# Moving the in-place block sums of each node-tile pair from the GpSimd program to the Vector program in the fast-matmul pipeline of the SAGE layers

A Trainium2 kernel in raw Bass, reviewed for correctness before it was run.

## The reference

~~~python
import numpy as np
import jax
import jax.numpy as jnp
def _softmax(x, axis=-1):
    return jax.nn.softmax(x, axis=axis)
def _gelu(x):
    return jax.nn.gelu(x, approximate=True)
def _silu(x):
    return jax.nn.silu(x)
def _sigmoid(x):
    return jax.nn.sigmoid(x)
def _layernorm(x, axis=-1, eps=1e-05):
    m = jnp.mean(x, axis=axis, keepdims=True)
    v = jnp.var(x, axis=axis, keepdims=True)
    return (x - m) / jnp.sqrt(v + eps)
def _scatter_add(tgt, idx, src, axis=0):
    return tgt.at[idx].add(src)
def _segment_sum(src, seg, n):
    return jax.ops.segment_sum(src, seg, n)
kernel_name = 'mk_gnn_ffn_d2_gnn_r8_7cca6f'
def setup_inputs(seed: int=0):
    np.random.seed(seed)
    _w = jnp.asarray
    def _rec_inputs():
        import jax
        import jax.numpy as jnp
        _gk = jax.random.key(seed)
        x = -0.0003747 + 1 * jax.random.normal(jax.random.fold_in(_gk, 1), (1250, 1024), jnp.float32)
        _s = jax.random.randint(jax.random.fold_in(_gk, 2), (10000,), 0, 1250, jnp.int32)
        _d = jax.random.randint(jax.random.fold_in(_gk, 3), (10000,), 0, 1250, jnp.int32)
        _loop = jnp.arange(1250, dtype=jnp.int32)
        src = jnp.concatenate([_s, _d, _loop])
        dst = jnp.concatenate([_d, _s, _loop])
        _o = jnp.argsort(dst, stable=True)
        src = src[_o]
        dst = dst[_o]
        return (x, src, dst)
    x, src, dst = _rec_inputs()
    def _L0_gnn_setup():
        import jax, jax.numpy as jnp
        import numpy as np
        N_DIAS = 64
        L = 60
        N = N_DIAS * L
        E = N_DIAS * L * (L - 1)
        D = 1024
        H = 512
        K = 4
        def _build_edges():
            idx = np.arange(L)
            src = np.repeat(idx, L)
            dst = np.tile(idx, L)
            m = src != dst
            src, dst = (src[m], dst[m])
            offs = (np.arange(N_DIAS) * L)[:, None]
            row = (src[None, :] + offs).reshape(-1)
            col = (dst[None, :] + offs).reshape(-1)
            return (row.astype(np.int32), col.astype(np.int32))
        key = jax.random.key(seed)
        k0, k1, k2 = jax.random.split(key, 3)
        row, col = _build_edges()
        return {'emotions_feat': jax.random.normal(k0, (N, D), jnp.float32), 'W1': jax.random.normal(k1, (D, H), jnp.float32) * 0.02, 'b1': jnp.zeros((H,), jnp.float32), 'Wg': jax.random.normal(k2, (K, 2 * H, 1), jnp.float32) * 0.02, 'bg': jnp.zeros((K, 1), jnp.float32), 'row': jnp.asarray(row), 'col': jnp.asarray(col)}
    _L0_gnn_all = _L0_gnn_setup()
    _L0_gnn_in = {k: v for k, v in _L0_gnn_all.items() if k in ('W1', 'b1', 'Wg', 'bg')}
    del _L0_gnn_all
    def _L0_ffn_setup():
        import jax, jax.numpy as jnp
        import numpy as np
        B, C, D, O = (4, 512, 1024, 1024)
        PROJ = 256
        RANKS = [1, 2, 4, 8]
        E = len(RANKS)
        CLAMP_MAX = float(np.log(1.0 / 0.01))
        def _l2norm(v, axis):
            return v / jnp.maximum(jnp.linalg.norm(v, axis=axis, keepdims=True), 1e-12)
        key = jax.random.key(seed)
        ks = jax.random.split(key, 16)
        inp = {'x': jax.random.normal(ks[0], (B, C, D), dtype=jnp.float32), 'W': jax.random.normal(ks[1], (O, D), dtype=jnp.float32) / np.sqrt(D), 'Wp': jax.random.normal(ks[2], (PROJ, D), dtype=jnp.float32) / np.sqrt(D), 'bp': jnp.zeros((PROJ,), dtype=jnp.float32), 'sim': jax.random.normal(ks[3], (PROJ, E), dtype=jnp.float32) * 0.01, 'temp': jnp.full((1,), np.log(1.0 / 0.5), dtype=jnp.float32)}
        for i, r in enumerate(RANKS):
            inp[f'Wd{i}'] = jax.random.normal(ks[4 + 2 * i], (r, D), dtype=jnp.float32) / r
            inp[f'Wu{i}'] = jax.random.normal(ks[5 + 2 * i], (O, r), dtype=jnp.float32) * 0.01
        return inp
    _L0_ffn_all = _L0_ffn_setup()
    _L0_ffn_in = {k: v for k, v in _L0_ffn_all.items() if k in ('W', 'Wp', 'bp', 'sim', 'temp', 'Wd0', 'Wu0', 'Wd1', 'Wu1', 'Wd2', 'Wu2', 'Wd3', 'Wu3')}
    del _L0_ffn_all
    def _L1_gnn_setup():
        import jax, jax.numpy as jnp
        import numpy as np
        N_NODES = 3125
        N_EDGES = 50000
        D = 1024
        def _sage_layer(h, edge_src, edge_dst, deg_inv, W_self, W_neigh, b):
            msg = h[edge_src]
            agg = jax.ops.segment_sum(msg, edge_dst, num_segments=h.shape[0])
            mean = agg * deg_inv[:, None]
            return h @ W_self + mean @ W_neigh + b
        key = jax.random.key(seed)
        ks = jax.random.split(key, 8)
        s = 1.0 / np.sqrt(D)
        return {'x': jax.random.normal(ks[0], (N_NODES, D), dtype=jnp.float32), 'edge_src': jax.random.randint(ks[1], (N_EDGES,), 0, N_NODES, dtype=jnp.int32), 'edge_dst': jax.random.randint(ks[2], (N_EDGES,), 0, N_NODES, dtype=jnp.int32), 'W_self0': jax.random.normal(ks[3], (D, D), dtype=jnp.float32) * s, 'W_neigh0': jax.random.normal(ks[4], (D, D), dtype=jnp.float32) * s, 'b0': jnp.zeros((D,), dtype=jnp.float32), 'W_self1': jax.random.normal(ks[5], (D, D), dtype=jnp.float32) * s, 'W_neigh1': jax.random.normal(ks[6], (D, D), dtype=jnp.float32) * s, 'b1': jnp.zeros((D,), dtype=jnp.float32)}
    _L1_gnn_all = _L1_gnn_setup()
    _L1_gnn_in = {k: v for k, v in _L1_gnn_all.items() if k in ('W_self0', 'W_neigh0', 'b0', 'W_self1', 'W_neigh1', 'b1')}
    del _L1_gnn_all
    def _L1_ffn_setup():
        import jax, jax.numpy as jnp
        import numpy as np
        DIM = 1024
        NUM_EXPERTS = 8
        HIDDEN = 512
        CAP_FACTOR = 2.0
        B, S = (4, 256)
        key = jax.random.key(seed)
        ks = jax.random.split(key, 6)
        scale_r = 1.0 / np.sqrt(DIM)
        scale_1 = 1.0 / np.sqrt(DIM)
        scale_2 = 1.0 / np.sqrt(HIDDEN)
        return {'x': jax.random.normal(ks[0], (B, S, DIM), dtype=jnp.float32), 'router_w': jax.random.uniform(ks[1], (NUM_EXPERTS, DIM), jnp.float32, -scale_r, scale_r), 'w1': jax.random.uniform(ks[2], (NUM_EXPERTS, DIM, HIDDEN), jnp.float32, -scale_1, scale_1), 'b1': jax.random.uniform(ks[3], (NUM_EXPERTS, HIDDEN), jnp.float32, -scale_1, scale_1), 'w2': jax.random.uniform(ks[4], (NUM_EXPERTS, HIDDEN, DIM), jnp.float32, -scale_2, scale_2), 'b2': jax.random.uniform(ks[5], (NUM_EXPERTS, DIM), jnp.float32, -scale_2, scale_2)}
    _L1_ffn_all = _L1_ffn_setup()
    _L1_ffn_in = {k: v for k, v in _L1_ffn_all.items() if k in ('router_w', 'w1', 'b1', 'w2', 'b2')}
    del _L1_ffn_all
    return {'x': x, 'src': src, 'dst': dst, 'L0_gnn_W1': _L0_gnn_in['W1'], 'L0_gnn_b1': _L0_gnn_in['b1'], 'L0_gnn_Wg': _L0_gnn_in['Wg'], 'L0_gnn_bg': _L0_gnn_in['bg'], 'L0_ffn_W': _L0_ffn_in['W'], 'L0_ffn_Wp': _L0_ffn_in['Wp'], 'L0_ffn_bp': _L0_ffn_in['bp'], 'L0_ffn_sim': _L0_ffn_in['sim'], 'L0_ffn_temp': _L0_ffn_in['temp'], 'L0_ffn_Wd0': _L0_ffn_in['Wd0'], 'L0_ffn_Wu0': _L0_ffn_in['Wu0'], 'L0_ffn_Wd1': _L0_ffn_in['Wd1'], 'L0_ffn_Wu1': _L0_ffn_in['Wu1'], 'L0_ffn_Wd2': _L0_ffn_in['Wd2'], 'L0_ffn_Wu2': _L0_ffn_in['Wu2'], 'L0_ffn_Wd3': _L0_ffn_in['Wd3'], 'L0_ffn_Wu3': _L0_ffn_in['Wu3'], 'L1_gnn_W_self0': _L1_gnn_in['W_self0'], 'L1_gnn_W_neigh0': _L1_gnn_in['W_neigh0'], 'L1_gnn_b0': _L1_gnn_in['b0'], 'L1_gnn_W_self1': _L1_gnn_in['W_self1'], 'L1_gnn_W_neigh1': _L1_gnn_in['W_neigh1'], 'L1_gnn_b1': _L1_gnn_in['b1'], 'L1_ffn_router_w': _L1_ffn_in['router_w'], 'L1_ffn_w1': _L1_ffn_in['w1'], 'L1_ffn_b1': _L1_ffn_in['b1'], 'L1_ffn_w2': _L1_ffn_in['w2'], 'L1_ffn_b2': _L1_ffn_in['b2']}
def reference(x, src, dst, L0_gnn_W1, L0_gnn_b1, L0_gnn_Wg, L0_gnn_bg, L0_ffn_W, L0_ffn_Wp, L0_ffn_bp, L0_ffn_sim, L0_ffn_temp, L0_ffn_Wd0, L0_ffn_Wu0, L0_ffn_Wd1, L0_ffn_Wu1, L0_ffn_Wd2, L0_ffn_Wu2, L0_ffn_Wd3, L0_ffn_Wu3, L1_gnn_W_self0, L1_gnn_W_neigh0, L1_gnn_b0, L1_gnn_W_self1, L1_gnn_W_neigh1, L1_gnn_b1, L1_ffn_router_w, L1_ffn_w1, L1_ffn_b1, L1_ffn_w2, L1_ffn_b2):
    import jax
    import jax.numpy as jnp
    def _L0_gnn_ref(emotions_feat, W1, b1, Wg, bg, row, col):
        import jax, jax.numpy as jnp
        import numpy as np
        N_DIAS = 64
        L = 60
        N = N_DIAS * L
        E = N_DIAS * L * (L - 1)
        D = 1024
        H = 512
        K = 4
        def _build_edges():
            idx = np.arange(L)
            src = np.repeat(idx, L)
            dst = np.tile(idx, L)
            m = src != dst
            src, dst = (src[m], dst[m])
            offs = (np.arange(N_DIAS) * L)[:, None]
            row = (src[None, :] + offs).reshape(-1)
            col = (dst[None, :] + offs).reshape(-1)
            return (row.astype(np.int32), col.astype(np.int32))
        n = emotions_feat.shape[0]
        x1 = emotions_feat @ W1 + b1
        h = x1.shape[1]
        deg = jax.ops.segment_sum(jnp.ones_like(col, x1.dtype), col, num_segments=n)
        dis = jnp.clip(deg, 1.0) ** (-0.5)
        norm = dis[row] * dis[col]
        gnn = x1
        for k in range(Wg.shape[0]):
            Wi, Wj = (Wg[k, :h], Wg[k, h:])
            x_i = gnn[col]
            x_j = gnn[row]
            alpha = jnp.tanh(x_i @ Wi + x_j @ Wj + bg[k])
            msg = norm[:, None] * alpha * x_j
            agg = jax.ops.segment_sum(msg, col, num_segments=n)
            gnn = gnn + agg
        return jnp.concatenate([x1, gnn], axis=1)
    def _L0_ffn_ref(x, W, Wp, bp, sim, temp, Wd0, Wu0, Wd1, Wu1, Wd2, Wu2, Wd3, Wu3):
        import jax, jax.numpy as jnp
        import numpy as np
        B, C, D, O = (4, 512, 1024, 1024)
        PROJ = 256
        RANKS = [1, 2, 4, 8]
        E = len(RANKS)
        CLAMP_MAX = float(np.log(1.0 / 0.01))
        def _l2norm(v, axis):
            return v / jnp.maximum(jnp.linalg.norm(v, axis=axis, keepdims=True), 1e-12)
        base = jnp.einsum('bcd,od->bco', x, W)
        xf = x.reshape(-1, x.shape[-1])
        proj = _l2norm(xf @ Wp.T + bp, axis=1)
        simn = _l2norm(sim, axis=0)
        scale = jnp.exp(jnp.minimum(temp, CLAMP_MAX))
        logits = proj @ simn * scale
        lw = jax.nn.softmax(logits, axis=1)
        top1 = jnp.argmax(lw, axis=1)
        ret = jnp.where(jnp.arange(E)[None, :] == top1[:, None], lw, 0.0)
        ret = ret.reshape(x.shape[0], x.shape[1], E)
        downs = (Wd0, Wd1, Wd2, Wd3)
        ups = (Wu0, Wu1, Wu2, Wu3)
        l = jnp.stack([jnp.einsum('bcr,or->bco', jnp.einsum('bcd,rd->bcr', x, d), u) for d, u in zip(downs, ups)], axis=2)
        res = jnp.sum(ret[..., None] * l, axis=2)
        return base + res
    def _L1_gnn_ref(x, edge_src, edge_dst, W_self0, W_neigh0, b0, W_self1, W_neigh1, b1):
        import jax, jax.numpy as jnp
        import numpy as np
        N_NODES = 3125
        N_EDGES = 50000
        D = 1024
        def _sage_layer(h, edge_src, edge_dst, deg_inv, W_self, W_neigh, b):
            msg = h[edge_src]
            agg = jax.ops.segment_sum(msg, edge_dst, num_segments=h.shape[0])
            mean = agg * deg_inv[:, None]
            return h @ W_self + mean @ W_neigh + b
        N = x.shape[0]
        deg = jax.ops.segment_sum(jnp.ones_like(edge_dst, dtype=x.dtype), edge_dst, num_segments=N)
        deg_inv = 1.0 / jnp.maximum(deg, 1.0)
        h = jax.nn.relu(_sage_layer(x, edge_src, edge_dst, deg_inv, W_self0, W_neigh0, b0))
        out = _sage_layer(h, edge_src, edge_dst, deg_inv, W_self1, W_neigh1, b1)
        return out
    def _L1_ffn_ref(x, router_w, w1, b1, w2, b2):
        import jax, jax.numpy as jnp
        import numpy as np
        DIM = 1024
        NUM_EXPERTS = 8
        HIDDEN = 512
        CAP_FACTOR = 2.0
        B, S = (4, 256)
        Bz, Sz, Dz = x.shape
        E = router_w.shape[0]
        capacity = max(1, int(Sz * CAP_FACTOR / E) + 1)
        scores = jax.nn.softmax(jnp.einsum('bsd,ed->bse', x, router_w), axis=-1)
        scores_t = jnp.swapaxes(scores, 1, 2)
        gate_vals, sel_idx = jax.lax.top_k(scores_t, capacity)
        b_idx = jnp.arange(Bz)[:, None, None]
        tokens = x[b_idx, sel_idx]
        h = jnp.einsum('becd,edh->bech', tokens, w1) + b1[None, :, None, :]
        h = jax.nn.gelu(h, approximate=False)
        y = jnp.einsum('bech,ehd->becd', h, w2) + b2[None, :, None, :]
        gated = y * gate_vals[..., None]
        out = jnp.zeros_like(x).at[b_idx, sel_idx].add(gated)
        return out
    x = x + _L0_gnn_ref(_layernorm(x, axis=-1), L0_gnn_W1, L0_gnn_b1, L0_gnn_Wg, L0_gnn_bg, src, dst)
    x = x + _L0_ffn_ref(_layernorm(x, axis=-1)[None], L0_ffn_W, L0_ffn_Wp, L0_ffn_bp, L0_ffn_sim, L0_ffn_temp, L0_ffn_Wd0, L0_ffn_Wu0, L0_ffn_Wd1, L0_ffn_Wu1, L0_ffn_Wd2, L0_ffn_Wu2, L0_ffn_Wd3, L0_ffn_Wu3)[0]
    x = x + _L1_gnn_ref(_layernorm(x, axis=-1), src, dst, L1_gnn_W_self0, L1_gnn_W_neigh0, L1_gnn_b0, L1_gnn_W_self1, L1_gnn_W_neigh1, L1_gnn_b1)
    x = x + _L1_ffn_ref(_layernorm(x, axis=-1)[None], L1_ffn_router_w, L1_ffn_w1, L1_ffn_b1, L1_ffn_w2, L1_ffn_b2)[0]
    return x
_drawn_inputs = setup_inputs
def setup_inputs(seed=0):
    import zlib
    import numpy as np
    out = dict(_drawn_inputs(seed))
    spreads = {'L0_gnn_b1': (0.0, 0.1),
     'L0_gnn_bg': (0.0, 0.1),
     'L0_ffn_bp': (0.0, 0.8),
     'L1_gnn_b0': (0.0, 0.1),
     'L1_gnn_b1': (0.0, 0.1)}
    factors = {'L0_ffn_Wd1': 2.735,
     'L0_ffn_Wu1': 2.868,
     'L0_ffn_Wd2': 4.062,
     'L0_ffn_Wu2': 4.25,
     'L0_ffn_Wd3': 8.0,
     'L0_ffn_Wu3': 7.979,
     'L1_ffn_b1': 56.033,
     'L1_ffn_b2': 8.0}
    for name, (base, spread) in spreads.items():
        noise = np.random.default_rng([zlib.crc32(name.encode()), seed]).standard_normal(out[name].shape)
        drawn = base * np.exp(spread * noise) if base else spread * noise
        out[name] = jnp.asarray(drawn.astype(out[name].dtype))
    for name, factor in factors.items():
        out[name] = (out[name] * factor).astype(out[name].dtype)
    return out
~~~

## The kernel before

This version passed the check below.

Parts that the change does not touch are left out, as marked.

~~~python
from contextlib import ExitStack, contextmanager
import concourse.bass as bass
from concourse import mybir
from concourse.alu_op_type import AluOpType as ALU
ACT = mybir.ActivationFunctionType
F32, F16, I32 = mybir.dt.float32, mybir.dt.float16, mybir.dt.int32
AX_X = mybir.AxisListType.X
NODES, D = 1250, 1024
NT, TP = 10, 128
NP = NT * TP
CC = 512
MEANS = ((0, 3), (3, 6), (6, 10))
assert NP >= NODES + 2
P = 128
KT = D // P
H = 512
HOPS = 4
EDGES, EP = 21250, 125
NCH = EDGES // EP
assert NCH * EP == EDGES
WIN = 50
NWIN = NODES // WIN
GC, GV = 6, 2
PAIRS = NCH // 2
assert PAIRS * 2 == NCH
BATCHES = ((0, 2), (2, 4), (4, 7), (7, 10))
LOADS = ((0, 2), (2, 4), (4, 10))
HALF = 5 * TP
PROJ = 256
RANKS = (1, 2, 4, 8)
NR = sum(RANKS)
NE = 8
CAP = max(1, int(NODES * 2.0 / NE) + 1)
TAIL = 64
WT = 2 * P + TAIL
FW = CAP + CAP % 2
SLOTS = ((0, P), (P, P), (2 * P, TAIL))
assert 2 * P < CAP <= FW <= WT
GS = 1024.0
EPS = 1e-5
SA, SW = 16.0, 256.0
UNSCALE = 1.0 / (SA * SW)
PRODUCTS = (("a11", "b11"), ("s1", "t1"), ("a22", "t4"), ("s2", "t2"), ("a12", "b21"), ("s4", "b22"), ("s3", "t3"))
PARTS = ("b11", "b21", "b22", "t1", "t2", "t3", "t4")
LEFT_OF = {right: left for left, right in PRODUCTS}
PAIRS_N = 5
PASSES = 4
LAST_OF_LAYER = (2 * PAIRS_N - 1, 4 * PAIRS_N - 1)
def order_of_products():
    seq = []
    for n in range(PASSES * PAIRS_N):
        for left, right in PRODUCTS:
            if right != "t4":
                seq.append((n, right))
# ... lines 55 to 59 left out
SEQ = order_of_products()
HALF_ROUNDS = 8
DONE = {key: at + 1 for at, key in enumerate(SEQ)}
QUAD = {"b11": (0, 0), "b21": (0, 0), "t2": (0, 1), "b22": (0, 1), "t1": (1, 1), "t3": (1, 1), "t4": (1, 0)}
FINAL = ("b21", "b22", "t3", "t4")
# ... lines 65 to 72 left out
KEPT = {}
for n_, right_ in SEQ:
    if right_ in FINAL:
        own_ = own_pass(n_)
        KEPT[n_, right_] = 1 + sum(1 for n2, r2 in KEPT if own_pass(n2) == own_ and (own_ is False or r2 == right_))
class Steps:
    def __init__(self, eng, sem):
# ... lines 80 to 103 left out
STEP = 3
CUTS = 2 ** STEP - 1
BITS = 30
TOP = 6
COARSE = 2 ** TOP - 1
ROUNDS = (BITS - TOP) // STEP
assert TOP + STEP * ROUNDS == BITS
LINKS = 13
CW = WIN + 2
HALVES = ((0, 2), (1, 4))
assert NT * CW < 2048 and TP == 128 and NWIN > 2 * NT
WINDOWS = tuple(range(2 * t, 2 * t + 2) if t < 5 else range(3 * t - 5, 3 * t - 2) for t in range(NT))
assert [w for ws in WINDOWS for w in ws] == list(range(NWIN))
ROWS = ((0, 3), (3, 2), (5, 3), (8, 2))
LOGIT_MAX = 4.605170185988092
# ... lines 119 to 212 left out
def build(nc, a):
    with ExitStack() as ctx:
        group = [ctx]
        def sb(name, shape, dt):
            return group[-1].enter_context(nc.sbuf_tensor(name, shape, dt))
        def sem(name):
            return ctx.enter_context(nc.semaphore(name))
        def sem2(name):
            return [sem(f"{name}{j}") for j in range(2)]
        def dram(name, shape, dt):
            return nc.dram_tensor(name, shape, dt).ap()
        x1_d = dram("x1_d", (NP, H), F32)
        xg_d = dram("xg_d", (NP, H), F32)
        out_d = nc.dram_tensor("out", (NP, D), F32, kind="ExternalOutput").ap()
# ... lines 227 to 230 left out
        ps = ctx.enter_context(nc.psum_tensor("ps", [P, 8, 512], F32))
# ... lines 232 to 368 left out
        WPN = KT * (PROJ + NR)
# ... lines 370 to 437 left out
        half2 = cy[:, 0, :].bitcast(F16).rearrange("p (k n) -> p k n", k=4)
        ys = (cx, yb1)
        xr = ring_b[:].rearrange("p a b n -> p (a b n)").bitcast(F32).rearrange("p (j n) -> p j n", j=2)
        four = [w_[:].rearrange("p r k n -> p (r k n)").rearrange("p (b a k n) -> p b a k n", b=4, a=2, k=4) for w_ in (wa, wb)]
# ... lines 442 to 452 left out
        slots = {"a11": ring_a[:, 0], "s1": ring_a[:, 1], "s2": ring_b[:, 0], "a12": ring_b[:, 1], "s4": ring_b[:, 2],
                 "s3": ring_b[:, 3]}
        def slot(n, left):
            return slots[left] if left != "a22" else ring_c[:, n % 2]
        gC.close()
        group.pop()
# ... lines 459 to 470 left out
        COARSE_N = COARSE * NE
# ... lines 472 to 503 left out
        A, B = LN("A"), LN("B", 2, 1, nb, NT, NT)
        D_ = LN("D", 1, 1 + NT, nb + NT // 2, 2 * NT, 2 * NT, 1 - (NT - 2))
        s_B_res, s_B_st = sem2("s_B_res"), sem2("s_B_st")
        s_yl, s_aff, s_yn, s_hi, s_lo, s_sum = sem2("s_yl"), sem("s_aff"), sem("s_yn"), sem("s_hi"), sem("s_lo"), sem("s_sum")
        s_pm, s_evv, s_eva, s_gh, s_gl = (sem("s_" + n) for n in ("pm", "evv", "eva", "gh", "gl"))
        s_mm, s_mo, s_relu, s_hst, s_res, s_xr, s_add = (
# ... lines 510 to 538 left out
        TURN_B = [32 * (NT // 2 - 1) + 16, 32 * (NT // 2) + 16]
        TURN_D = [TURN_B[j] + 32 * (NT // 2) for j in range(2)]
        s_t = dict(zip([left for left, _ in PRODUCTS], (s_edges, s_w1t, s_small, s_A_st[0], s_A_st[1], s_w1f[0], s_w1f[1])))
        T_0 = dict(zip(s_t, (48, 32, 64, 16 * 6, 16 * 4, 16, 16)))
        s_st, ST_0 = s_xg + s_B_res, (80, 80, 160, 160)
# ... lines 544 to 551 left out
        PLACE = (0, 1, 1, 0)
        AT = {"a11": 0, "a12": 1, "a22": 2, "s3": 3, "s1": 4, "s2": 5, "s4": 6}
        LOWS = {"a11": 1, "a12": 1, "a22": 2, "s3": 3, "s1": 3, "s2": 4, "s4": 4}
        FIRST = {"b21": "b11", "b22": "t2", "t3": "t1"}
# ... lines 556 to 560 left out
        def tile_part(n, right):
            return 2 * (n % PAIRS_N) + QUAD[right][0], slice(512 * QUAD[right][1], 512 * QUAD[right][1] + 512)
        def evicted(eng, n, right):
            eng.wait_ge(s_eva if on_scalar(n, right) else s_evv, EVICTED[n, right])
# ... lines 565 to 607 left out
        def transposes(pe, L, i, j, hi, lo, bank=0):
            t = 2 * i + j
            pe.wait_ge(L.lo, L.m + t + 1)
            pe.wait_ge(L.ev, 2 * (L.e + t) + 2)
            for part, y_ in enumerate((hi, lo)):
                for k in range(KT):
                    ins = pe.transpose(bank16(bank + part)[:, k * P:k * P + TP], y_[:, k * P:(k + 1) * P],
                                       ident16[0:TP, 0:TP])
            ins.then_inc(L.tr, 1)
# ... lines 617 to 631 left out
        def _(g):
# ... lines 633 to 671 left out
            for h in range(2):
                rows_ = slice(h * TAIL, (h + 1) * TAIL)
                link(g.iota(io_i[rows_, 0:1], [[1, 1]], base=NODES - (CAP - 2 * P), channel_multiplier=1))
                link(g.tensor_copy(pads[rows_, 2:3], io_i[rows_, 0:1]))
# ... lines 676 to 751 left out
                            ln_a(t + 2)
                        if t in (1, 4):
                            coefficients(2 if t == 1 else 3)
                        if t == 7:
                            source_scale(1, 0, 5)
                add_x(t)
            source_scale(3, 5, NT)
            g.wait_ge(s_win, NWIN)
            for h, n in enumerate((6, 4)):
                g.wait_ge(s_A_st[h], 16 * n)
            g.sem_inc(s_hopz, 1)
            def slices(w):
                v = w.rearrange("(c p) n -> c p n", p=P)
                return lambda c: v[c] if isinstance(c, int) else v[bass.ds(c, 1)].rearrange("o p n -> (o p) n")
            def whole(w, dst, done, buf=stage, turn=None):
                convert(slices(w), KT, 1024, lambda c: tile_of(dst[:, 0], c), lambda c: tile_of(dst[:, 1], c), done, buf, turn)
            def hop_turn(r):
                if isinstance(r, int):
                    g.wait_ge(s_hlo, NT * (2 * HOPS - 1) + 2)
                else:
                    g.wait_ge(s_abc, r + 2)
                    g.sem_inc(s_tick, 1)
            g.wait_ge(s_hlo, 2 * NT + 2)
            whole(a["ffnW"], wa, s_wf, turn=hop_turn)
            WEIGHTS = [slices(a[n]) for n in ("ws0", "wn0", "ws1", "wn1")]
            def load_weights(k, r, buf):
                u, c = r % 2, r // 2
                if r >= 2:
                    g.wait_ge(s_wd, HALF_ROUNDS * k + r - 1)
                for row in range(2):
                    g.dma_start(quads(buf, u)[:, row], WEIGHTS[k](c + 4 * row).rearrange(
                        "p (o n) -> p o n", o=2)[:, :, 256 * u:256 * u + 256]).then_inc(s_wl[u], 16)
            def lows_of_blocks(k, r, buf):
                u, c, st = r % 2, r // 2, quads(buf, r % 2)
                g.wait_ge(s_wh, HALF_ROUNDS * k + r + 1)
                for right, row, o in (("b11", 0, 0), ("b21", 1, 0), ("b22", 1, 1)):
                    g.tensor_tensor(piece(k, right, 1, c, u), st[:, row, o], piece(k, right, 0, c, u), ALU.subtract)
                link(g.tensor_tensor(st[:, 0, 0], st[:, 0, 1], st[:, 0, 0], ALU.subtract))
                g.tensor_tensor(st[:, 0, 1], st[:, 1, 1], st[:, 0, 1], ALU.subtract)
                link(g.tensor_tensor(st[:, 1, 1], st[:, 1, 1], st[:, 0, 0], ALU.subtract))
                g.tensor_tensor(st[:, 1, 0], st[:, 1, 0], st[:, 1, 1], ALU.subtract).then_inc(s_wt, 1)
            def lows_of_sums(r, buf):
                u, c, st = r % 2, r // 2, quads(buf, r % 2)
                g.wait_ge(s_whs, r + 1)
                for right, row, o in (("t1", 0, 0), ("t3", 0, 1), ("t4", 1, 0), ("t2", 1, 1)):
                    ins = g.tensor_tensor(piece(0, right, 1, c, u), st[:, row, o], piece(0, right, 0, c, u), ALU.subtract)
                ins.then_inc(s_wd, 1)
            def sums(m):
                y_ = ys[m % 2]
                left, right_ = slice(0, 512), slice(512, 1024)
                g.wait_ge(s_lo, 4 * m + 2)
                link(g.tensor_tensor(y_[:, 1, right_], y_[:, 1, left], y_[:, 1, right_], ALU.add))
                g.tensor_tensor(y_[:, 1, left], y_[:, 0, left], y_[:, 1, left], ALU.subtract).then_inc(s_sum, 1)
                link(g.tensor_tensor(y_[:, 0, left], y_[:, 1, right_], y_[:, 0, left], ALU.subtract))
                g.tensor_tensor(y_[:, 0, right_], y_[:, 0, right_], y_[:, 0, left], ALU.subtract).then_inc(s_sum, 1)
            g.wait_ge(s_bcc, 1)
            for j in range(2):
                g.wait_ge(s_xg[j], 16 * (NT // 2))
            load_weights(0, 0, stage_b), load_weights(0, 1, stage_b)
            lows_of_blocks(0, 0, stage_b)
            for r in range(HALF_ROUNDS):
                if r + 1 < HALF_ROUNDS:
                    lows_of_blocks(0, r + 1, stage_b)
                lows_of_sums(r, stage_b)
                if r + 2 < HALF_ROUNDS:
                    load_weights(0, r + 2, stage_b)
            sums(0)
            def weights_in_pair(k, c):
                if 1 <= c < 4:
                    load_weights(k, 2 * c + 1, stage)
                if c < 4:
                    lows_of_blocks(k, 2 * c, stage)
                    if c < 3:
                        load_weights(k, 2 * c + 2, stage)
                    lows_of_blocks(k, 2 * c + 1, stage)
            for l in range(2):
                if l == 0:
                    g.wait_ge(B.mm, NT)
                    load_weights(1, 0, stage), load_weights(1, 1, stage)
                else:
                    load_weights(2, 0, stage), load_weights(2, 1, stage)
                    for r in range(HALF_ROUNDS):
                        lows_of_blocks(2, r, stage)
                        if r + 2 < HALF_ROUNDS:
                            load_weights(2, r + 2, stage)
                        if r == 3:
                            sums(10)
                    g.wait_ge(s_wd, HALF_ROUNDS * 3)
                    load_weights(3, 0, stage), load_weights(3, 1, stage)
                for c in range(PAIRS_N):
                    sums(10 * l + c + 1)
                    weights_in_pair(1 + 2 * l, c)
                for c in range(PAIRS_N - 1):
                    sums(10 * l + PAIRS_N + c + 1)
            def add_rest(t):
                j = t % 2
                if isinstance(t, int):
                    i = t // 2
                    g.wait_ge(s_res[j], 16 * (NT // 2 + i + 1))
                    g.wait_ge(s_xr[j], 16 * (i + 1))
                    g.tensor_tensor(cx[:, j], cx[:, j], xr[:, j], ALU.add).then_inc(s_add, 1)
            def full_d(i, j):
                t = 2 * i + j
                g.wait_ge(D_.aff, D_.r + t + 1)
                g.sem_inc(s_tick, 1)
                g.wait_ge(D_.lo, D_.m + t)
                g.sem_inc(s_tick, 1)
                g.tensor_scalar(cy[:, 0, :], cr[:, j, :], lnv[:, 1, j:j + 1], lnv[:, 2, j:j + 1],
                                ALU.mult, ALU.add).then_inc(D_.y, 1)
            def low_d(i, j):
                g.wait_ge(D_.y, D_.n + 2 * i + j + 1)
                g.sem_inc(s_tick, 1)
                ln_low(g, D_, i, j, cy, dyh[:, j, 0, :], dyh[:, j, 1, :])
            add_rest(0), add_rest(1)
            for t in range(NT - 2):
                full_d(t // 2, t % 2), low_d(t // 2, t % 2), add_rest(t + 2)
            full_d(NT // 2 - 1, 0), low_d(NT // 2 - 1, 0)
            g.wait_ge(D_.aff, D_.r + NT)
            g.wait_ge(D_.lo, D_.m + NT - 1)
            for h in range(2):
                cc = slice(512 * h, 512 * h + 512)
                g.tensor_scalar(cy[:, 0, cc], cr[:, 1, cc], lnv[:, 1, 1:2], lnv[:, 2, 1:2], ALU.mult, ALU.add).then_inc(D_.y, 1)
            g.wait_ge(s_sc, NT)
            g.sem_inc(s_tick, 1)
            link(g.tensor_scalar(tot[:], sc[:], GS, 1.0, ALU.mult, ALU.mult))
            for part in range(1, 4):
                link(g.tensor_copy(tokg[:, :, :, part], tot[:]))
                if part < 3:
                    link(g.tensor_tensor(tot[:], tot[:], tokg[:, :, :, part], ALU.subtract))
            g.sem_inc(s_tok, 1)
            def gather(i, j):
                e = 2 * i + j
                g.wait_ge(s_idx, e + 1)
                g.wait_ge(s_etr, 3 * e + 3)
                g.sem_inc(s_tick, 1)
                for c, (_, n) in enumerate(SLOTS):
                    g.indirect_dma_start(out=gx[0:n, j, c, :], out_offset=None, in_=h_d[:, :],
                                         in_offset=bass.IndirectOffsetOnAxis(ap=idx[0:n, j, c:c + 1], axis=0)).then_inc(s_gx[j][c], 16)
            def scatter(i, j):
                e = 2 * i + j
                for c in range(3):
# ... lines 893 to 909 left out
        def _(sp):
# ... lines 911 to 929 left out
            def turn(j, hi, lo, out):
                for part, y_ in enumerate((hi, lo)):
                    sp.dma_start_transpose(out[part], y_).then_inc(s_turn[j], 16)
            def turn_a(t):
                j = t % 2
# ... lines 935 to 1000 left out
            def load_pair(m):
                if m >= 2:
                    sp.wait_ge(s_lo, 4 * (m - 2) + 4)
                i = m % PAIRS_N
                for j in range(2):
                    sp.wait_ge((s_B_st if m < 10 else s_hst)[j], 16 * ((i if m in range(0, 5) or m in range(10, 15) else 4) + 1))
                    sp.dma_start(ys[m % 2][:, j, :], rows(x2_d if m < 10 else h1_d, 2 * i + j)).then_inc(s_yl[m % 2], 16)
            def turn_part(m, left):
                right = dict(PRODUCTS)[left]
                sp.wait_ge(s_lo, 4 * m + LOWS[left])
                if left == "a22" and m >= 2:
                    sp.wait_ge(s_pm, DONE[m - 2, right])
                if left != "a22" and m >= 1:
                    sp.wait_ge(s_pm, DONE[m - 1, right])
                sp.dma_start_transpose(slot(m, left), stg[:, AT[left]].rearrange("p a n -> p (a n)")).then_inc(s_t[left], 16)
            def store_self(n, right):
                t, cc = tile_part(n, right)
# ... lines 1018 to 1078 left out
            for t in range(NT):
# ... lines 1080 to 1086 left out
                if t == 5:
                    for left in ("a11", "a22", "s1", "s2"):
                        turn_part(10, left)
                    load_pair(12)
                    for left in ("a12", "s4", "s3"):
                        turn_part(10, left)
            for n in range(2 * PAIRS_N, 4 * PAIRS_N):
                pair_moves(n)
            for q_ in range(4):
                sp.wait_ge(s_st[q_], ST_0[q_] + 32 * PAIRS_N)
            def load_rest(t, j):
                sp.dma_start(cx[0:TP, j, :], rows(self_d, t)).then_inc(s_res[j], 16)
                sp.dma_start(xr[:, j, :], rows(x2_d, t)).then_inc(s_xr[j], 16)
            sp.wait_ge(s_lo, 4 * 18 + 4)
            sp.wait_ge(s_pm, DONE[19, "t3"])
            load_rest(0, 0), load_rest(1, 1)
            def store_out(i, j):
                sp.wait_ge(s_mo, NT + 2 * i + j + 1)
                sp.dma_start(rows(out_d, 2 * i + j), cr[:, j, :]).then_inc(s_N_st[j], 16)
            sp.wait_ge(s_lo, 4 * 19 + 4)
            sp.dma_start(rw[:], a["rw"].rearrange("(k p) n -> p k n", p=P)).then_inc(s_dc, 16)
            sp.dma_start(eb1[:], a["eb1"]).then_inc(s_dc, 16)
# ... lines 1109 to 1161 left out
        def _(pe):
# ... lines 1163 to 1373 left out
            def product(n, right):
                left = LEFT_OF[right]
                pe.wait_ge(s_t[left], T_0[left] + 16 * (n + 1))
                blk, acc = sets[PLACE[n // PAIRS_N]][right], ps[:, bank_of(n, right), :]
                begins = right in ("b11", "t1", "b21")
                for k in range(4):
                    for part, w_ in ((0, 0), (0, 1), (1, 0)):
                        ins = pe.matmul(acc, slot(n, left)[:, 4 * part + k, :], part_of(blk, w_)[:, k, :],
                                        start=(begins and k == 0 and part == 0 and w_ == 0), stop=(k == 3 and part == 1),
                                        skip_group_check=True)
# ... lines 1384 to 1603 left out
        def _(s):
# ... lines 1605 to 1708 left out
            def copy16(o, x_):
                return s.activation(o, x_, ACT.Copy)
            def gate_b(i, j):
                t = 2 * i + j
                s.wait_ge(s_ss, t + 2)
# ... lines 1714 to 1743 left out
            def normal(m, j):
                if m < PAIRS_N:
                    s.wait_ge(s_aff, m + 1)
                else:
                    s.wait_ge(s_yl[m % 2], 32 * (m // 2 + 1))
                s.activation(ys[m % 2][0:TP, j, :], ys[m % 2][0:TP, j, :], ACT.Identity, scale=lnc[:, m % PAIRS_N, 0, j:j + 1],
                             bias=lnc[:, m % PAIRS_N, 1, j:j + 1]).then_inc(s_yn, 1)
            def high_a(m, j):
# ... lines 1752 to 1755 left out
                if j == 0:
                    s.wait_ge(s_t["a11"], T_0["a11"] + 16 * m), s.wait_ge(s_t["a12"], T_0["a12"] + 16 * m)
                    s.activation(stg[:, 0:2, 0, :], ys[m % 2][0:TP, 0, :].rearrange("p (b n) -> p b n", b=2), ACT.Copy).then_inc(s_hi, 1)
                else:
                    s.wait_ge(s_t["a22"], T_0["a22"] + 16 * m)
                    s.activation(stg[:, 2, 0, :], ys[m % 2][0:TP, 1, 512:1024], ACT.Copy).then_inc(s_hi, 1)
            def high_s(m):
                for at_, j, two in ((3, 1, ("s3", "s1")), (5, 0, ("s2", "s4"))):
                    s.wait_ge(s_sum, 2 * m + 2 - j)
                    for left in two:
                        s.wait_ge(s_t[left], T_0[left] + 16 * m)
                    s.activation(stg[:, at_:at_ + 2, 0, :], ys[m % 2][0:TP, j, :].rearrange("p (b n) -> p b n", b=2),
                                 ACT.Copy).then_inc(s_hi, 1)
            def keep(n, right):
# ... lines 1770 to 1780 left out
            def first_ready(i, j):
                if i == 0:
                    if j == 0:
                        s.wait_ge(s_wp, 2)
                    normal(0, j), high_a(0, j)
            staged_late(lambda a_, b_, _: s.Fori(a_, b_), none, none, ln_b, [(gate_b, 0), (first_weights, 0)],
                        (none, none, first_ready, none, none))
            high_s(0)
# ... lines 1789 to 1858 left out
            def tail():
# ... lines 1860 to 1865 left out
                for h in range(2):
                    cc = slice(512 * h, 512 * h + 512)
                    s.activation(dyh[:, 1, 0, cc], cr[:, 1, cc], ACT.Identity, scale=lnv[:, 1, 1:2],
                                 bias=lnv[:, 2, 1:2]).then_inc(D_.hi, 1)
                for h in range(2):
                    kk = slice(4 * h, 4 * h + 4)
                    s.wait_ge(D_.tr, D_.e + NT + h)
                    s.activation(dyT[:, 1, 0, kk, 0:TP], bank16(HALVES[0][h]).rearrange("p (k n) -> p k n", n=P)[:, kk, 0:TP],
# ... lines 1874 to 1918 left out
        def _(v):
# ... lines 1920 to 2178 left out
            def up_weights():
# ... lines 2180 to 2183 left out
                NW = 3 * NR
# ... lines 2185 to 2227 left out
            def col(n):
                return sml[:, n:n + 1]
            def gate_b(i, j):
                t = 2 * i + j
                v.wait_ge(s_pj, t + 1)
# ... lines 2233 to 2237 left out
                for e in range(4):
                    link(v.tensor_tensor_reduce(junk[:], q[:], simn[:, e, :], 1.0, 0.0, ALU.mult, ALU.add, sm4[:, 0, e:e + 1]))
            def gate_b2(i, j):
                t = 2 * i + j
                v.wait_ge(s_nrm, t + 2)
# ... lines 2243 to 2247 left out
                v.sem_inc(s_lg, 1)
            def gate_b3(i, j):
                t = 2 * i + j
                v.wait_ge(s_ex, t + 1)
# ... lines 2252 to 2265 left out
                link(v.tensor_copy(zcat[:, j, 0:NR], zr[:, 1, 0:NR]))
                v.tensor_tensor(zcat[:, j, 2 * NR:3 * NR], zr[:, 1, 0:NR], zcat[:, j, 0:NR], ALU.subtract).then_inc(s_zc, 1)
            def copy_down(i, j):
                t = 2 * i + j
                v.wait_ge(s_zt, t + 1)
                v.tensor_copy(zT[:, 0:TP], bank16(7)[0:48, 0:TP]).then_inc(s_ztc, 1)
            def out_b(i, j):
                t = 2 * i + j
                v.wait_ge(B.mm, t + 1)
                v.wait_ge(s_B_res[j], 32 * (i + 1))
                for c in range(2):
                    ins = v.scalar_tensor_tensor(cr[:, j, c * 512:(c + 1) * 512], ps[0:TP, 2 + 2 * j + c, :], UNSCALE,
                                                 cr[:, j, c * 512:(c + 1) * 512], ALU.mult, ALU.add)
                link(ins)
                v.sem_inc(B.out, 1)
            def stats_p(m):
                v.wait_ge(s_yl[m % 2], 32 * (m // 2 + 1))
                for j in range(2):
                    for c in range(2):
                        ins = v.bn_stats(bstat[:, j, c, :], ys[m % 2][0:TP, j, c * 512:(c + 1) * 512])
                link(ins)
            def coefficients_p(m):
                v.bn_aggr(mv[:, 0, :], bstat[:, 0])
                link(v.bn_aggr(mv[:, 1, :], bstat[:, 1]))
                ve, z, z2 = lnv[:, 0, :], lnv[:, 3, :], lnv[:, 4, :]
                link(v.tensor_scalar(ve, mv[:, :, 1], EPS, None, ALU.add))
                link(v.tensor_scalar(z.bitcast(I32), ve.bitcast(I32), -0.5, float(0x5F3759DF), ALU.mult, ALU.add))
                c_ = 1.0
                for _ in range(3):
                    link(v.tensor_tensor(z2, z, z, ALU.mult))
                    link(v.tensor_tensor(z2, z2, ve, ALU.mult))
                    link(v.scalar_tensor_tensor(z, z2, -3.0 * c_ * c_, z, ALU.add, ALU.mult))
                    c_ *= -2.0 * c_ * c_
                v.tensor_scalar(lnc[:, m, 0, :], z, SA / c_, None, ALU.mult)
                v.scalar_tensor_tensor(lnc[:, m, 1, :], mv[:, :, 0], -SA / c_, z, ALU.mult, ALU.mult).then_inc(s_aff, 1)
            def low_a_p(m, j):
                v.wait_ge(s_hi, 4 * m + 1 + j)
                if j == 0:
                    v.tensor_tensor(stg[:, 0:2, 1, :], ys[m % 2][0:TP, 0, :].rearrange("p (b n) -> p b n", b=2),
                                    stg[:, 0:2, 0, :], ALU.subtract).then_inc(s_lo, 1)
                else:
                    v.tensor_tensor(stg[:, 2, 1, :], ys[m % 2][0:TP, 1, 512:1024], stg[:, 2, 0, :], ALU.subtract).then_inc(s_lo, 1)
            def low_s_p(m, j):
                at_ = 3 if j else 5
                v.wait_ge(s_hi, 4 * m + 4 - j)
                v.tensor_tensor(stg[:, at_:at_ + 2, 1, :], ys[m % 2][0:TP, j, :].rearrange("p (b n) -> p b n", b=2),
                                stg[:, at_:at_ + 2, 0, :], ALU.subtract).then_inc(s_lo, 1)
            def weight_low(k, c, u):
                st = quads(stage, u)
                v.wait_ge(s_whs, HALF_ROUNDS * k + 2 * c + u + 1)
                for right, row, o in (("t1", 0, 0), ("t3", 0, 1), ("t4", 1, 0), ("t2", 1, 1)):
                    ins = v.tensor_tensor(piece(k, right, 1, c, u), st[:, row, o], piece(k, right, 0, c, u), ALU.subtract)
                ins.then_inc(s_wd, 1)
            def evict(n, right):
                q_ = quarter(cr, right)
                j, h = QUAD[right]
                v.wait_ge(s_pm, DONE[n, right])
                own, k = own_pass(n), n // PAIRS_N
                if right in FIRST:
                    evicted(v, n, FIRST[right])
                    other = q_
                else:
                    other = bias[:, 512 * h:512 * h + 512]
                    if n == 0:
                        v.wait_ge(s_B_st[j], 16 * (NT // 2))
                        v.wait_ge(s_bias0, 32)
                    elif n == 10:
                        v.wait_ge(s_hst[j], 16 * (NT // 2))
                        v.wait_ge(s_bias1, 16)
                    else:
                        v.wait_ge(s_st[2 * j + h], ST_0[2 * j + h] + 16 * (n if n < 10 else n - 5))
                v.scalar_tensor_tensor(q_, ps[0:TP, bank_of(n, right), :], UNSCALE if own else 1.0 / SW, other,
                                       ALU.mult, ALU.add).then_inc(s_evv, 1)
            def g_low(n, right):
                t, cc = tile_part(n, right)
                v.wait_ge(s_gh, KEPT[n, right])
                v.tensor_tensor(gs[n // 10][t][:, 1, cc], quarter(cr, right), gs[n // 10][t][:, 0, cc],
                                ALU.subtract).then_inc(s_gl, 1)
            last = NT // 2 - 1
            def end_b():
                stats_p(0), coefficients_p(0)
                gate_b(last, 0), low_a_p(0, 0), gate_b2(last, 0), copy_down(last - 1, 1), gate_b3(last, 0), out_b(last - 1, 1)
                gate_b(last, 1), low_a_p(0, 1), gate_b2(last, 1), copy_down(last, 0), gate_b3(last, 1), low_s_p(0, 1)
                out_b(last, 0), copy_down(last, 1), low_s_p(0, 0), out_b(last, 1), stats_p(1), coefficients_p(1)
            staged_late(step.loop, stats_b,
                        none, none,
                        [(gate_b, 0), (low_b, -2), (gate_b2, 0), (copy_down, 1), (gate_b3, 0), (out_b, 1)],
                        (none, none, none, none, none), LINKS + 44, end_b)
            def pair(n, k, c):
                m, own = n + 1, own_pass(n)
                prep = m % 10 != 0
                stats = n + 2 < PAIRS_N
                if not own and n % PAIRS_N:
                    g_low(n - 1, "t3")
                if stats:
                    stats_p(n + 2)
                if own:
                    evict(n, "b11")
                if prep:
                    low_a_p(m, 0), low_a_p(m, 1)
                if own:
                    if c:
                        weight_low(k, c - 1, 1)
                    evict(n, "t1")
                if stats:
                    coefficients_p(n + 2)
                if n and own_pass(n - 1):
                    evict(n - 1, "t4")
                elif n % PAIRS_N:
                    g_low(n - 1, "t4")
                if prep:
                    low_s_p(m, 1)
                if own:
                    evict(n, "t2")
                if prep:
                    low_s_p(m, 0)
                evict(n, "b21"), evict(n, "b22")
                if own and c < 4:
                    weight_low(k, c, 0)
                if not own:
                    g_low(n, "b21")
                evict(n, "t3")
                if not own:
                    g_low(n, "b22")
            def mean_out(t):
                j = t % 2
                v.wait_ge(s_mm, t + 1)
                v.wait_ge(s_res[j], 16 * (t // 2 + 1))
                for c in range(2):
                    cc = slice(c * 512, (c + 1) * 512)
                    ins = v.scalar_tensor_tensor(cr[:, j, cc], ps[0:TP, 2 + 2 * j + c, :], dinv[:, t:t + 1], cr[:, j, cc],
                                                 ALU.mult, ALU.add)
                ins.then_inc(s_mo, 1)
            def two_passes(n0, k):
                for c in range(2 * PAIRS_N):
                    pair(n0 + c, k, c % PAIRS_N)
                g_low(n0 + 9, "t3"), g_low(n0 + 9, "t4")
            two_passes(0, 1)
            for t in range(NT):
                mean_out(t)
                if t < HALF_ROUNDS:
                    weight_low(2, t // 2, t % 2)
                if t == 3:
                    low_a_p(10, 0), low_a_p(10, 1)
                if t == 4:
                    low_s_p(10, 1), low_s_p(10, 0)
            two_passes(10, 3)
            def out_c(i, j):
                t = 2 * i + j
                v.wait_ge(s_mm, NT + t + 1)
                v.wait_ge(s_add, t + 1)
                if t >= 2:
                    v.wait_ge(D_.y, D_.n + t - 1)
                    v.wait_ge(D_.hi, D_.m + t - 1)
                    v.wait_ge(s_N_st[j], 16 * i)
                for c in range(2):
                    cc = slice(c * 512, (c + 1) * 512)
                    ins = v.scalar_tensor_tensor(cr[:, j, cc], ps[0:TP, 2 + 2 * j + c, :], dinv[:, t:t + 1], cx[0:TP, j, cc],
                                                 ALU.mult, ALU.add)
                link(ins)
                v.sem_inc(s_mo, 1)
            v.sem_inc(D_.out, 2)
            def col(j, n):
                return rtmp[:, j, n:n + 1]
            def logits(i, j):
                t = 2 * i + j
                v.wait_ge(D_.mm, t + 1)
                if isinstance(t, int) and t == NT - 1:
                    link(v.tensor_reduce(col(j, 16), ps[0:TP, 6 + j, 0:8], AX_X, ALU.max))
                else:
                    link(v.tensor_copy(rtmp[:, j, 0:8], ps[0:TP, 6 + j, 8:16]))
                    link(v.tensor_tensor(rtmp[:, j, 8:16], ps[0:TP, 6 + j, 0:8], rtmp[:, j, 0:8], ALU.add))
                    v.sem_inc(D_.out, 1)
                    link(v.tensor_reduce(col(j, 16), rtmp[:, j, 8:16], AX_X, ALU.max))
                link(v.tensor_scalar(col(j, 17), col(j, 16), -UNSCALE, None, ALU.mult))
                v.sem_inc(s_dl, 1)
            def scores(i, j):
                t = 2 * i + j
                v.wait_ge(s_dex, t + 1)
                link(v.tensor_reduce(col(j, 18), rtmp[:, j, 24:32], AX_X, ALU.add))
                link(v.reciprocal(col(j, 19), col(j, 18)))
                if isinstance(t, int) and t == NT - 1:
                    link(v.tensor_scalar(col(j, 20), col(j, 19), live[:, 0:1], None, ALU.mult))
                    v.tensor_scalar(sc[:, t, :], rtmp[:, j, 24:32], col(j, 20), live[:, 1:2], ALU.mult, ALU.add).then_inc(s_sc, 1)
                else:
                    v.tensor_scalar(tile_of(sc, t), rtmp[:, j, 24:32], col(j, 19), None, ALU.mult).then_inc(s_sc, 1)
            def coarse_marks(i, j):
                t = 2 * i + j
                v.wait_ge(s_sc, t + 1)
                v.sem_inc(s_tick, 1)
                v.tensor_tensor(tile_of(above, t), tile_of(sc, t).unsqueeze(1).to_broadcast([TP, COARSE, NE]),
# ... lines 2457 to 2485 left out
            def tail():
# ... lines 2487 to 2490 left out
                for h in range(2):
                    cc = slice(512 * h, 512 * h + 512)
                    v.wait_ge(D_.y, D_.n + NT + h)
                    v.wait_ge(D_.hi, D_.m + NT + h)
                    v.tensor_tensor(dyh[:, 1, 1, cc], cy[:, 0, cc], dyh[:, 1, 0, cc], ALU.subtract).then_inc(D_.lo, 1)
                for h in range(2):
                    kk = slice(4 * h, 4 * h + 4)
                    v.wait_ge(D_.tr, D_.e + NT + 2 + h)
                    v.tensor_copy(dyT[:, 1, 1, kk, 0:TP],
# ... lines 2500 to 2583 left out
            def out(i, j, c):
# ... lines 2585 to 2593 left out
                for o in range(2):
                    v.wait_ge(s_f2, 5 * e + 2 * c + o + 11)
                    oo = slice(o * 512, (o + 1) * 512)
                    v.scalar_tensor_tensor(yb[:, c, oo], ps[:, 6 + (j + o) % 2, :], UNSCALE, eb2[:, j, oo],
                                           ALU.mult, ALU.add).then_inc(s_y, 1)
# ... lines 2599 to 2618 left out
def kernel(**inputs):
# ... lines 2620 to 2644 left out
    aps = {n: nc.dram_tensor("in_" + n, x.shape, mybir.dt.from_np(x.dtype), kind="ExternalInput").ap()
# ... lines 2646 to 2650 left out
~~~

## The change

Each pair of node tiles needs four in-place sums and differences in `ys[m % 2]`, which feed the `s1` to `s4` operands of the seven-product scheme. The change takes these four operations from GpSimd and issues them on Vector right after `low_a_p(m, 0), low_a_p(m, 1)`. There the wait on `s_lo` is left out. Vector is faster at two-input elementwise work, a semaphore round trip disappears from the chain, and GpSimd is left with weights only.

~~~diff
--- before.py
+++ after.py
@@ -795,16 +795,8 @@
                 g.wait_ge(s_whs, r + 1)
                 for right, row, o in (("t1", 0, 0), ("t3", 0, 1), ("t4", 1, 0), ("t2", 1, 1)):
                     ins = g.tensor_tensor(piece(0, right, 1, c, u), st[:, row, o], piece(0, right, 0, c, u), ALU.subtract)
                 ins.then_inc(s_wd, 1)
-            def sums(m):
-                y_ = ys[m % 2]
-                left, right_ = slice(0, 512), slice(512, 1024)
-                g.wait_ge(s_lo, 4 * m + 2)
-                link(g.tensor_tensor(y_[:, 1, right_], y_[:, 1, left], y_[:, 1, right_], ALU.add))
-                g.tensor_tensor(y_[:, 1, left], y_[:, 0, left], y_[:, 1, left], ALU.subtract).then_inc(s_sum, 1)
-                link(g.tensor_tensor(y_[:, 0, left], y_[:, 1, right_], y_[:, 0, left], ALU.subtract))
-                g.tensor_tensor(y_[:, 0, right_], y_[:, 0, right_], y_[:, 0, left], ALU.subtract).then_inc(s_sum, 1)
             g.wait_ge(s_bcc, 1)
             for j in range(2):
                 g.wait_ge(s_xg[j], 16 * (NT // 2))
             load_weights(0, 0, stage_b), load_weights(0, 1, stage_b)
@@ -814,9 +806,8 @@
                     lows_of_blocks(0, r + 1, stage_b)
                 lows_of_sums(r, stage_b)
                 if r + 2 < HALF_ROUNDS:
                     load_weights(0, r + 2, stage_b)
-            sums(0)
             def weights_in_pair(k, c):
                 if 1 <= c < 4:
                     load_weights(k, 2 * c + 1, stage)
                 if c < 4:
@@ -833,17 +824,12 @@
                     for r in range(HALF_ROUNDS):
                         lows_of_blocks(2, r, stage)
                         if r + 2 < HALF_ROUNDS:
                             load_weights(2, r + 2, stage)
-                        if r == 3:
-                            sums(10)
                     g.wait_ge(s_wd, HALF_ROUNDS * 3)
                     load_weights(3, 0, stage), load_weights(3, 1, stage)
                 for c in range(PAIRS_N):
-                    sums(10 * l + c + 1)
                     weights_in_pair(1 + 2 * l, c)
-                for c in range(PAIRS_N - 1):
-                    sums(10 * l + PAIRS_N + c + 1)
             def add_rest(t):
                 j = t % 2
                 if isinstance(t, int):
                     i = t // 2
@@ -2309,8 +2295,15 @@
                 at_ = 3 if j else 5
                 v.wait_ge(s_hi, 4 * m + 4 - j)
                 v.tensor_tensor(stg[:, at_:at_ + 2, 1, :], ys[m % 2][0:TP, j, :].rearrange("p (b n) -> p b n", b=2),
                                 stg[:, at_:at_ + 2, 0, :], ALU.subtract).then_inc(s_lo, 1)
+            def sums(m):
+                y_ = ys[m % 2]
+                left, right_ = slice(0, 512), slice(512, 1024)
+                link(v.tensor_tensor(y_[:, 1, right_], y_[:, 1, left], y_[:, 1, right_], ALU.add))
+                v.tensor_tensor(y_[:, 1, left], y_[:, 0, left], y_[:, 1, left], ALU.subtract).then_inc(s_sum, 1)
+                link(v.tensor_tensor(y_[:, 0, left], y_[:, 1, right_], y_[:, 0, left], ALU.subtract))
+                v.tensor_tensor(y_[:, 0, right_], y_[:, 0, right_], y_[:, 0, left], ALU.subtract).then_inc(s_sum, 1)
             def weight_low(k, c, u):
                 st = quads(stage, u)
                 v.wait_ge(s_whs, HALF_ROUNDS * k + 2 * c + u + 1)
                 for right, row, o in (("t1", 0, 0), ("t3", 0, 1), ("t4", 1, 0), ("t2", 1, 1)):
@@ -2344,9 +2337,9 @@
             last = NT // 2 - 1
             def end_b():
                 stats_p(0), coefficients_p(0)
                 gate_b(last, 0), low_a_p(0, 0), gate_b2(last, 0), copy_down(last - 1, 1), gate_b3(last, 0), out_b(last - 1, 1)
-                gate_b(last, 1), low_a_p(0, 1), gate_b2(last, 1), copy_down(last, 0), gate_b3(last, 1), low_s_p(0, 1)
+                gate_b(last, 1), low_a_p(0, 1), sums(0), gate_b2(last, 1), copy_down(last, 0), gate_b3(last, 1), low_s_p(0, 1)
                 out_b(last, 0), copy_down(last, 1), low_s_p(0, 0), out_b(last, 1), stats_p(1), coefficients_p(1)
             staged_late(step.loop, stats_b,
                         none, none,
                         [(gate_b, 0), (low_b, -2), (gate_b2, 0), (copy_down, 1), (gate_b3, 0), (out_b, 1)],
@@ -2361,9 +2354,9 @@
                     stats_p(n + 2)
                 if own:
                     evict(n, "b11")
                 if prep:
-                    low_a_p(m, 0), low_a_p(m, 1)
+                    low_a_p(m, 0), low_a_p(m, 1), sums(m)
                 if own:
                     if c:
                         weight_low(k, c - 1, 1)
                     evict(n, "t1")
@@ -2405,9 +2398,9 @@
                 mean_out(t)
                 if t < HALF_ROUNDS:
                     weight_low(2, t // 2, t % 2)
                 if t == 3:
-                    low_a_p(10, 0), low_a_p(10, 1)
+                    low_a_p(10, 0), low_a_p(10, 1), sums(10)
                 if t == 4:
                     low_s_p(10, 1), low_s_p(10, 0)
             two_passes(10, 3)
             def out_c(i, j):
~~~

## The check

The check is the build for the chip, then a run in the instruction-level simulator with its race detector on. The run must end, and the outputs must be finite and agree with the reference within bounds. The ways it can end:

A. it passes
B. a data race: two accesses to the same memory (SBUF, PSUM or DRAM) that nothing orders, a PSUM bank conflict among them
C. a semaphore race: a wait that different increments can meet, or an increment or clear that is not ordered with a wait and can change what the wait sees
D. deadlock or hang: instructions wait on each other for ever, whether the build finds the cycle, the simulator stops, or the run times out
E. NaN or inf turns up in an output or on the way
F. wrong values: finite, but they differ from the reference by more than the check allows
G. a read of memory that was never written or still holds another tile's data, or an access out of bounds
H. the build refuses the kernel: no space, an operand or instruction that the hardware rules do not allow, or a check of the builder such as low-precision accumulation
I. the chip stops the program with an error

## The review, before the run

**The sums themselves.**
- Scalar's `high_a(m, 0)` and `high_a(m, 1)` read `ys` before the sums overwrite it. `low_a_p(m, 1)` waits `s_hi >= 4m + 2`, so both reads are finished. Safe.
- `low_a_p` reads `ys` on Vector just before `sums` writes it. This is write-after-read on one in-order engine. The old GpSimd code had the same shape: its second operation read `y_[:, 0, left]` and its third wrote it with no link between. Low risk.
- The read-after-write pairs inside `sums` go through `link`. The VectorE page of the Trainium skill says program order alone does not protect these. Safe.
- `high_s(m)` waits `s_sum >= 2m + 1` and `2m + 2`. `low_s_p` then waits `s_hi` 4m+3 and 4m+4, so it follows the sums through Scalar. Safe.
- Calls cover m = 0 in `end_b`, 1..9 and 11..19 in `pair` (`prep` skips m % 10 == 0), and 10 at `t == 3`. That gives 40 increments of `s_sum` from one engine, as before.
- `load_pair(m)` waits `s_lo >= 4(m-2) + 4`, which comes after the sums of m-2. Safe.
- `sums(0)` adds two links in `end_b`. That tail already holds more than one loop trip's links, so it appears to be counted separately from `LINKS + 44`.
- No new wait cycle appears, since `sums` waits only on its own links.
- Operand partitions match, and the arithmetic is the same fp32.

**What GpSimd loses.** Each removed `sums(m)` also held GpSimd at `g.wait_ge(s_lo, 4 * m + 2)`, so every later GpSimd action needs another order.

- Start of k = 1: `g.wait_ge(B.mm, NT)` still stands before `load_weights(1, 0, stage)`. The last B matmul should need `copy_down(last, 1)`, which follows `low_a_p(0, 1)`. Plausibly safe.
- Inside k = 1: rounds r >= 2 wait `s_wd >= 8k + r - 1`, so each half of `stage` is free first. Safe.
- Start of k = 3: an explicit `g.wait_ge(s_wd, HALF_ROUNDS * 3)`. Safe.
- Tail: `add_rest(0)` waits `s_res` and `s_xr`, and those loads wait `s_lo >= 76`. Safe.

**Start of k = 2, the least trusted place.** The `else` branch opens with `load_weights(2, 0, stage), load_weights(2, 1, stage)`. For r < 2 `load_weights` waits for nothing. Before the change, `sums(5)` to `sums(9)` ran first, and the last waited `s_lo >= 38`. `low_a_p(9, 1)` runs in pair 8, well after pair 4, where Vector issues `weight_low(1, 3, 1)`, the last reader of `stage`. That wait was the only thing protecting the buffer.

Now the GpSimd sequence is:
1. `load_weights(1, 7)` waits `s_wd >= 14`.
2. `lows_of_blocks(1, 6)` runs, then `lows_of_blocks(1, 7)` waits `s_wh >= 16`, writes the sums into `quads(stage, 1)` in place and raises `s_wt`.
3. `weights_in_pair(1, 4)` does nothing.
4. The DMAs into `quads(stage, 0)` and `quads(stage, 1)` are issued at once.

For half 1, Scalar can convert the sums only after that last `s_wt`. Vector's `weight_low(1, 3, 1)` then reads `st` after `s_whs >= 16` and brings `s_wd` to 16. GpSimd waits for neither, so the DMA write is unordered against both reads. It is not even ordered against GpSimd's own last unlinked write to `st`. For half 0, the visible waits reach only `s_wd >= 14`, while `weight_low(1, 3, 0)` brings it to 15.

The hidden Scalar code cannot repair half 1, because no wait stands between the `s_wt` increment and the DMA on GpSimd. A missing `g.wait_ge(s_wd, 16)` is what the removed waits used to supply. The race detector should report this on `stage`. Without it, the k = 1 low parts would be corrupted.

Chances: A 5%, B 87%, C 2%, D 1%, E 0.5%, F 3%, G 0.5%, H 0.5%, I 0.5%.

Forecast: B

## The result

The version failed with a data race.

~~~text
RaceCondition: Single-core race (core 0)
WRITE(stage) without proper synchronization with prior op READ(stage) which is DVE instruction #1321, but this WRITE is only synchronized with DVE instructions through #1313. The current op is SDMA packets on SWDGE queue 0 (qPoolDynamic) engines 0,1,2,3,4,5,6,7,8,9,10,11,12,13,14,15 (#40 on engine 0).
Prior Instruction I-19949 : DVE TensorTensor wait:S[s_whs]>=15 out=[dt.float16@wa_set+15872:[[16384, 128], [1, 256]]] in=[dt.float32@stage_set:[[2048, 128], [1, 256]], dt.float16@wa_set+13824:[[16384, 128], [1, 256]]] op=AluOpType.subtract 
Current Instruction I-713 :  PL DMACopy out=[dt.float32@stage_set:[[2048, 128], [256, 2], [1, 256]]] in=[dt.float32@in_ws1_set:[[512, 256], [1, 1], [1, 256]]] queue=qPoolDynamic mode=Copy oob_is_err=True cce_op=AluOpType.bypass single_packet=False ant_dge_precooked=False  update:S[s_stage0]+=16
~~~

## The repair

A later version passed the same check. Against the failing version:

~~~diff
--- before.py
+++ after.py
@@ -770,20 +770,20 @@
                     g.wait_ge(s_hlo, NT * (2 * HOPS - 1) + 2)
                 else:
                     g.wait_ge(s_abc, r + 2)
                     g.sem_inc(s_tick, 1)
             g.wait_ge(s_hlo, 2 * NT + 2)
             whole(a["ffnW"], wa, s_wf, turn=hop_turn)
             WEIGHTS = [slices(a[n]) for n in ("ws0", "wn0", "ws1", "wn1")]
             def load_weights(k, r, buf):
                 u, c = r % 2, r // 2
-                if r >= 2:
-                    g.wait_ge(s_wd, HALF_ROUNDS * k + r - 1)
+                if r >= 2 or k >= 2:
+                    g.wait_ge(s_wd, HALF_ROUNDS * k + max(r - 1, 0))
                 for row in range(2):
                     g.dma_start(quads(buf, u)[:, row], WEIGHTS[k](c + 4 * row).rearrange(
                         "p (o n) -> p o n", o=2)[:, :, 256 * u:256 * u + 256]).then_inc(s_wl[u], 16)
             def lows_of_blocks(k, r, buf):
                 u, c, st = r % 2, r // 2, quads(buf, r % 2)
                 g.wait_ge(s_wh, HALF_ROUNDS * k + r + 1)
                 for right, row, o in (("b11", 0, 0), ("b21", 1, 0), ("b22", 1, 1)):
                     g.tensor_tensor(piece(k, right, 1, c, u), st[:, row, o], piece(k, right, 0, c, u), ALU.subtract)
                 link(g.tensor_tensor(st[:, 0, 0], st[:, 0, 1], st[:, 0, 0], ALU.subtract))
~~~

## Why

**The fault.** The change removes every GpSimd `sums(m)`, and with each one its `g.wait_ge(s_lo, 4 * m + 2)`. Those waits also kept GpSimd from overwriting `stage` too early at the start of k = 2. The `else` branch opens with `load_weights(2, 0, stage), load_weights(2, 1, stage)`. In `load_weights` the only wait stands under `if r >= 2:`, so these two calls wait for nothing.

**The counts.** `s_wd` gets 8 increments from `lows_of_sums`, then one from each `weight_low(1, c, u)`: (1, 2, 1) makes 14, (1, 3, 0) makes 15 and (1, 3, 1) makes 16. GpSimd's last wait on it in k = 1 is in `load_weights(1, 7)`, at 8 + 7 - 1 = 14. After that come two `lows_of_blocks`, then `weights_in_pair(1, 4)`, which does nothing because c is 4. The k = 2 DMAs follow at once.

**The message.**
- The prior instruction waits `s_whs` >= 15 and reads `stage_set` at offset 0. `weight_low` waits `HALF_ROUNDS * k + 2 * c + u + 1`, and 8 + 6 + 0 + 1 = 15. So it is the `t1` subtraction of `weight_low(1, 3, 0)`.
- The current instruction reads `in_ws1_set` from its start into offset 0 of `stage_set`. That is row 0 of `load_weights(2, 0, stage)`.
- "Only synchronized with DVE instructions through #1313" fits a wait of 14. In pair 3, after the last subtraction of `weight_low(1, 2, 1)`, Vector issues `t1`, `t4`, `low_s_p(m, 1)`, `t2`, `low_s_p(m, 0)`, `b21` and `b22`, seven instructions. The read is the eighth, and 1313 + 8 = 1321. This takes one number per engine instruction and none for waits.

**Why the earlier version was ordered.** `sums(5)` waited `s_lo` >= 22, set by `low_a_p(5, 1)` in pair 4, after `weight_low(1, 3, 0)` in pair 3. `sums(6)` waited 26, set in pair 5, after `weight_low(1, 3, 1)` in pair 4. Both calls stood before the k = 2 loads.

**The repair.** The condition becomes `if r >= 2 or k >= 2:` and the wait `HALF_ROUNDS * k + max(r - 1, 0)`. For k = 2, r = 0 and r = 1 both wait 16. That is reached only when `weight_low(1, 3, 1)` has finished its reads, so both halves of `stage` are covered. For Vector's reads of half 0 alone 15 would have been enough.

This is a cure: the k = 2 DMAs are now issued only after Vector has read the old data, and the diff changes nothing but that wait. Since `weight_low(1, 3, 1)` waits `s_whs` >= 16, the wait also brings in the Scalar work behind that count; the Scalar lines are left out above.

For k = 3 the new waits are 24 each and only repeat `g.wait_ge(s_wd, HALF_ROUNDS * 3)`, which stands just before. For r >= 2 the number is unchanged. For k = 0 and 1 with r < 2 nothing changes. The moved sums on Vector are not touched by the repair, and the repaired version passed with them there.

**Not settled.** The run stopped at its first report. That half 1 was also unordered follows from the shown code, but no run shows it.

## On a chip

Yes, it could do harm: nothing orders the DMA after Vector's reads, so `weight_low` could subtract the `wn0` high parts from `ws1` weights and leave wrong low parts without an error. That rests on the code and on the Trainium skill's page on DMA bandwidth and descriptors, which says DMA engines do not wait on semaphores and any wait happens on the issuing sequencer beforehand. How often the timing would let it happen is not run.

## The review in hindsight

The review named the cause and the letter. The deciding step was to treat each removed `g.wait_ge(s_lo, 4 * m + 2)` as an order for everything GpSimd does later. It then went through the starts of k = 1, 2 and 3, where `load_weights` fills `stage` with r < 2, and found that the k = 2 start has no wait of its own.

It gave half 1 the main argument, while the tool reported half 0. Its line "For half 0, the visible waits reach only `s_wd >= 14`, while `weight_low(1, 3, 0)` brings it to 15" is exactly the reported pair. It rightly left open what the hidden Scalar lines might add for that half.

One statement is too firm: "Without it, the k = 1 low parts would be corrupted." That depends on timing, and no run shows it. Another is too narrow: "That wait was the only thing protecting the buffer" speaks of the wait of `sums(9)`, but the wait of `sums(6)` already came after both last reads of `stage`.

## What to carry to other kernels

When work moves from one engine to another, list the waits that leave with it and ask what else on the old engine relied on them. Here a wait that guarded `ys` also kept a later DMA off `stage`. Check especially the first trips of a loop over a reused buffer, where the code skips its own wait: count the buffer's release semaphore at the last remaining wait and compare it with the count after the last reader.
